# A change to a kernel

A Trainium2 kernel in raw Bass. Each change is traced through the code before it is run; then its result is given, and at the end why.

## The inputs

The reference program's inputs, by name, type and shape:

~~~text
L0_attn_a_x: float32 [4, 1024, 128]
L0_attn_a_Wqkv: float32 [384, 128]
L0_attn_a_bqkv: float32 [384]
L0_attn_a_Wo: float32 [128, 128]
L0_attn_a_bo: float32 [128]
L0_attn_b_W_in: float32 [2, 512, 128]
L0_attn_b_conv_w: float32 [2, 256, 4]
L0_attn_b_conv_b: float32 [2, 256]
L0_attn_b_W_x: float32 [2, 40, 256]
L0_attn_b_W_dt: float32 [2, 256, 8]
L0_attn_b_b_dt: float32 [2, 256]
L0_attn_b_A_log: float32 [2, 256, 16]
L0_attn_b_D: float32 [2, 256]
L0_attn_b_W_out: float32 [2, 128, 256]
L0_ffn_gate_weight: float32 [8, 128]
L0_ffn_shared_gate_up: float32 [1876, 128]
L0_ffn_shared_down: float32 [128, 938]
L0_ffn_experts_gate_up: float32 [8, 1876, 128]
L0_ffn_experts_down: float32 [8, 128, 938]
~~~

## The kernel

This version passes the check below. Parts that the changes do not touch are left out, as marked.

~~~python
from contextlib import ExitStack
import concourse.bass as bass
from concourse import mybir
import numpy as np
F32 = mybir.dt.float32
BF16 = mybir.dt.bfloat16
I32 = mybir.dt.int32
U32 = mybir.dt.uint32
ALU = mybir.AluOpType
ACT = mybir.ActivationFunctionType
AX = mybir.AxisListType
ds = bass.ds
P = 128
B, T, D = 4, 1024, 128
NT = B * T // P
# ... lines 16 to 23 left out
E, I = 8, 938
NC = -(-I // P)
# ... lines 26 to 29 left out
GU = 2 * FULL + TAIL
EXPERT = GU + NC * D
CA = 4
LODGERS = 8
SLOTS = 2 * NT + E - 1
UNROLL = 4
QUARTERS = 4
BATCH = 4
# ... lines 38 to 42 left out
NL, DI, NS, TAPS, RANK = 2, 256, 16, 4, 8
HALF = DI // P
# ... lines 45 to 50 stand in the diff
    eng.wait_ge(sem, value)
def hybrid_block_kernel(nc, a, out):
    ctx = ExitStack()
    with ctx:
# ... lines 55 to 58 left out
        X = sb("X", [P, NT * D])
        ident = sb("ident", [P, P])
        experts = sb("experts", [P, (E + 1) * EXPERT])
# ... lines 62 to 68 left out
        before = sb("before", [P, P])
# ... lines 70 to 87 left out
        def load_experts(sp):
            sp.dma_start(gateT[:], a["gateT"]).then_inc(experts_in, 16)
            for dst, name in shapes:
                sp.dma_start(dst[:], a[name]).then_inc(experts_in, 16)
            sp.dma_start(marks[:].rearrange("p k t -> p (k t)"), a["marks"]).then_inc(experts_in, 16)
# ... lines 93 to 98 stand in the diff
        spent = []
        spent_ffn = []
        shapes = [(ones_tile, "ones_tile"), (all_ones, "all_ones"), (before, "before"), (ahead, "ahead"),
                  (tile_number, "tile_number"), (tile_start, "tile_start"), (lane, "lane"), (spill, "spill")]
        EXPERTS_IN = 16 * (2 + len(shapes) + E + 1)
        def row_sums(dve, t):
# ... lines 105 to 114 stand in the diff
            dve.wait_ge(s_stats, nth * 2 - 1)
            dve.tensor_scalar(mu, mu, 0.5, None, ALU.mult)
            dve.tensor_scalar(var, var, 1.0 / D, EPS, ALU.mult, ALU.add)
            dve.scalar_tensor_tensor(gap, gap, 0.25, gap, ALU.mult, ALU.mult).then_inc(s_stats, 1)
            dve.wait_ge(s_stats, nth * 2)
            dve.tensor_tensor(var, var, gap, ALU.add).then_inc(s_var, 1)
        def inverses(dve, s_std, s_rstd, nth=1, of=whole):
            dve.wait_ge(s_std, nth)
            dve.reciprocal(of(rstd[:]), of(rstd[:])).then_inc(s_rstd, 1)
            dve.wait_ge(s_rstd, nth)
        def deviations(act, s_var, s_std, nth=1, of=whole):
            act.wait_ge(s_var, nth)
            act.activation(of(rstd[:]), of(rstd[:]), ACT.Sqrt).then_inc(s_std, 1)
        def layernorm(dve, dst, t):
            return dve.tensor_scalar(dst, X[:, ds(t * D, D)], mean[:, ds(t, 1)], rstd[:, ds(t, 1)], ALU.subtract, ALU.mult)
        def attention():
            scope = ExitStack()
            with scope:
                def tb(name, shape, dt=F32):
                    return sb(name, shape, dt, scope)
                def ts(name):
                    spent.append(sem("at_" + name, scope))
                    return spent[-1]
# ... lines 138 to 431 left out
        def ffn(n):
            scope = ExitStack()
            with scope:
                def tb(name, shape, dt=F32):
                    return sb(f"f{n}_" + name, shape, dt, scope)
                def ts(name):
                    made = sem(f"f{n}_" + name, scope)
                    if n == 0:
                        spent_ffn.append(made)
                    return made
# ... lines 442 to 457 left out
                with inner:
                    def tb(name, shape, dt=F32):
                        return sb(f"f{n}_" + name, shape, dt, inner)
# ... lines 461 to 500 left out
                    s_stats, s_var, s_std, s_rstd = ts("stats"), ts("var"), ts("std"), ts("rstd")
                    s_ln, s_turn, s_cols, s_logit = ts("ln"), ts("turn"), ts("cols"), ts("logit")
# ... lines 503 to 510 left out
                    GROUP = SEG // P
# ... lines 512 to 520 left out
                    def shared(chunk, end, groups, after=lambda g, c: None):
                        for k, g in enumerate(groups):
                            for c in range(NC):
# ... lines 524 to 529 stand in the diff
                            before(m)
                            for i in range(UNROLL):
                                body(m * UNROLL + i, i % 2, i)
# ... lines 533 to 538 left out
                    with nc.Block() as block:
                        @block.vector
                        def _(dve):
# ... lines 542 to 567 left out
                            def normalise():
                                dve.wait_ge(s_rexp, 1)
                                own(dve.tensor_reduce(red[:], probs, AX.X, ALU.add))
                                own(dve.reciprocal(red[:], red[:]))
                                own(dve.tensor_tensor(probs, probs, per_token(red[:]), ALU.mult))
# ... lines 573 to 691 left out
                            def combine(first, stop):
                                final = []
                                for j, g, w in SHARES[first:stop]:
# ... lines 695 to 697 left out
                                    ins = dve.scalar_tensor_tensor(X[:, j * D:(j + 1) * D], g[:, j, :], w[:, j:j + 1], X[:, j * D:(j + 1) * D],
# ... lines 699 to 702 left out
                                    row_sums(dve, j)
                            def beside_late(g, c):
# ... lines 705 to 710 stand in the diff
                                for j in range(NT - GROUP, NT):
                                    row_sums(dve, j)
                        @block.scalar
                        def _(act):
# ... lines 715 to 725 left out
                            def chunk(g, c, follows):
# ... lines 727 to 732 left out
                            def copy_out(g):
# ... lines 734 to 742 left out
                            def body(t, s, i):
                                if exists(t):
# ... lines 745 to 750 left out
                                    act.wait_ge(s_upB, t + 1)
                                    act.activation(gated[:, B_], GATE_B[:, 0:WB], ACT.Silu).then_inc(s_gB, 1)
# ... lines 753 to 759 stand in the diff
                            def turn(g):
                                wait(pe, s_cols, g - 1)
                                pe.wait_ge(s_ln, g + 1)
                                for i in range(GROUP):
                                    mm = pe.transpose((ta_ps, tb_ps)[g % 2][:, i * P:(i + 1) * P], rows[:, g * GROUP + i, :], ident[:])
                                mm.then_inc(s_turn, 1)
# ... lines 766 to 823 left out
                            def columns(where, rows, at, width):
                                return experts[0:rows, where + at:where + at + width] if isinstance(where, int) else experts[0:rows, ds(where + at, width)]
# ... lines 826 to 866 left out
                            if n:
                                pe.wait_ge(lodgers_in, 16 * LODGERS)
                            turn_in(0, 0)
                            pe.wait_ge(s_xS, GROUPS - LATE)
# ... lines 871 to 877 stand in the diff
                                for used in spent:
                                    sp.sem_clear(used)
# ... lines 880 to 886 left out
                            for q in range(2):
                                sp.wait_ge(s_home[q], (SLOTS + 1 - q) // 2 * 16)
                            for c in range(QUARTERS):
                                for q, g in enumerate((G0, G1)):
# ... lines 891 to 896 stand in the diff
                                    sp.wait_ge(s_sum, -(-2 * j.stop // COMBINED))
                                    if c == QUARTERS - 1:
                                        sp.wait_ge(s_xS, GROUPS)
                                    sp.dma_start(out.rearrange("(t p) d -> p t d", p=P)[:, j, :], X[:].rearrange("p (t d) -> p t d", d=D)[:, j, :]).then_inc(s_out, 16)
                                sp.wait_ge(s_out, 16 * QUARTERS)
                        @block.gpsimd
                        def _(pool):
# ... lines 904 to 934 left out
                            def turn(m):
                                found_tiles = UNROLL if not isinstance(m, int) or m < SLOTS // UNROLL else SLOTS % UNROLL
                                _, found = nc.values_load_multi_w_load_instructions(weights_at[0:1, ds(m, 1), 0:found_tiles], engines=[mybir.EngineType.Pool], min_val=0, max_val=(E - 1) * EXPERT)
                                for i, where in enumerate(found):
                                    t = m * UNROLL + i
                                    fetch(t, i % 2, where)
                                    if exists(t + 2):
                                        gather(t + 2, i % 2)
                                    if not isinstance(t, int) or t >= 2:
                                        home(t - 2, i % 2)
                            turn(0)
                            with pool.Fori(1, SLOTS // UNROLL) as m:
                                turn(m)
# ... lines 948 to 953 stand in the diff
                def tb(name, shape, dt=F32):
                    return sb("m_" + name, shape, dt, scope)
                def ts(name):
# ... lines 957 to 965 stand in the diff
                ACROSS_AT = {15: 2, 1: 5, 3: 8, 6: 11, 9: 14}
# ... lines 967 to 978 stand in the diff
                zu = tb("zu", [P, 2, 2 * HALF, SEG])
                parts = tb("parts", [3 * 32, 2, SEG], BF16)
                delta = tb("delta", [P, 2, HALF, SEG])
# ... lines 982 to 1004 stand in the diff
                rows_out = [nc.dram_tensor(f"m_rows_{k}", (2 * NS, SEG), F32, kind="Internal").ap() for k in range(2)]
                z = lambda U: zu[:, 1 - U % 2, 0:HALF, :]
                u = lambda U: zu[:, U % 2, HALF:2 * HALF, :]
                y = turned.rearrange("p (h t) -> p h t", h=HALF)
                ps = scope.enter_context(nc.psum_tensor("m_ps", [P, 8, SEG], F32))
                Y = ps[:, 0:HALF, :]
# ... lines 1011 to 1017 stand in the diff
                s_side0, s_side1, s_read0, s_read1 = ts("side0"), ts("side1"), ts("read0"), ts("read1")
                s_silu, s_rows, s_bc, s_rounded, s_less, s_parts = (ts(x) for x in ("silu", "rows", "bc", "rounded", "less", "parts"))
                s_soft, s_dt, s_dtu = ts("soft"), ts("dt"), ts("dtu")
                s_rows_out, s_b_rep, s_away, s_last, s_steps, s_shift = (ts(x) for x in ("rows_out", "b_rep", "away", "last", "steps", "shift"))
# ... lines 1022 to 1033 stand in the diff
                UNITS = lower[:LEAD] + [x for pair in zip(upper, lower[LEAD:]) for x in pair] + upper[len(lower) - LEAD:]
                N_UNITS = len(UNITS)
                STEPS = N_UNITS * NS
# ... lines 1037 to 1039 left out
                def columns_in(U, k):
                    l, s, t = UNITS[U]
                    at = PAD + t % C * SEG - HIST + k
                    return (xT if l == 0 else hT)[:, s, at:at + SEG]
# ... lines 1044 to 1052 stand in the diff
                    if V < N_UNITS:
                        uses0.append(("conv", V))
                        uses1.append(("conv", V))
# ... lines 1056 to 1065 left out
                nth0 = {use: k for k, use in enumerate(uses0)}
                nth1 = {use: k for k, use in enumerate(uses1)}
# ... lines 1068 to 1073 left out
                nth_away = {G: k for k, G in enumerate(G for G in range(STEPS) if G % NS in AWAY)}
                kept = [(U, n) for U in range(N_UNITS) if UNITS[U][2] % C < C - 1 for n in range(0, NS, 2)]
                nth_kept = {x: k for k, x in enumerate(kept)}
# ... lines 1077 to 1085 stand in the diff
                            sp.sem_clear(used)
                        for V in range(N_UNITS):
                            sp.wait_ge(s_bc, V + 1)
# ... lines 1089 to 1096 left out
                            for g in range(GROUPS):
                                Q = V * GROUPS + g
                                at = NS + g * C_GROUP
                                wait(sp, s_seen, (Q - C_RING + 1) * C_GROUP)
                                sp.dma_start(c_rep[:, Q % C_RING], rows_out[V % 2][at:at + C_GROUP, :].unsqueeze(0).to_broadcast([P, C_GROUP, SEG])).then_inc(s_c[Q % C_RING], 16)
                    @block.tensor
# ... lines 1103 to 1109 stand in the diff
                            mm.then_inc(s_side, 1)
                        def convolve(V, h, taps):
                            bank, s_side, s_read, nth = (SIDE0, s_side0, s_read0, nth0) if h == 0 else (SIDE1, s_side1, s_read1, nth1)
                            l = UNITS[V][0]
                            if taps[0] == 0:
# ... lines 1115 to 1118 left out
                                elif V:
# ... lines 1120 to 1122 left out
                                    else:
                                        pe.wait_ge(s_read1, nth1["turn", k] + 1)
                            for k in taps:
                                mm = pe.matmul(bank, conv_w[:, l, k, h * P:(h + 1) * P], columns_in(V, k), start=(k == 0), stop=(k == TAPS - 1))
                            if taps[-1] == TAPS - 1:
# ... lines 1128 to 1134 stand in the diff
                            for h in range(HALF):
                                mm = pe.matmul(SIDE1[0:XR], x_w[:, l * HALF + h, :], u(V)[:, h, :], start=(h == 0), stop=(h == HALF - 1))
# ... lines 1137 to 1145 left out
                        def gate(V, h):
                            bank, s_side, s_read, nth = (SIDE0, s_side0, s_read0, nth0) if h == 0 else (SIDE1, s_side1, s_read1, nth1)
# ... lines 1148 to 1219 left out
                        def project_out(W):
                            l = UNITS[W][0]
                            pe.wait_ge(s_y, W + 1)
                            if l < NL - 1:
                                for h in range(HALF):
                                    mm = pe.matmul(SIDE0, out_w[:, l * HALF + h, :], y[:, h, :], start=(h == 0), stop=(h == HALF - 1))
                            else:
                                for i in range(TILES):
# ... lines 1228 to 1237 stand in the diff
                        pe.wait_ge(s_w, WEIGHTS)
# ... lines 1239 to 1246 stand in the diff
                            rows_b(0, h)
                        for h in range(HALF):
# ... lines 1249 to 1255 stand in the diff
                            V, W = U + 1, U - 1
                            added = [m for m in ADDED[n] if m >= 0 or U]
# ... lines 1258 to 1299 left out
                    def _(act):
                        deviations(act, s_var, s_std)
                        def columns(k):
                            l, s, t = lower[k]
                            at = PAD + t % C * SEG
                            bank, s_side, s_read, nth = (SIDE0, s_side0, s_read0, nth0) if k < 2 else (SIDE1, s_side1, s_read1, nth1)
                            act.wait_ge(s_side, nth["turn", k] + 1)
                            act.activation(xT[:, s, at:at + SEG], bank, ACT.Copy).then_inc(s_read, 1)
                        def convolved(V, h):
                            bank, s_side, s_read, nth = (SIDE0, s_side0, s_read0, nth0) if h == 0 else (SIDE1, s_side1, s_read1, nth1)
                            lh = UNITS[V][0] * HALF + h
                            act.wait_ge(s_side, nth["conv", V] + 1)
                            act.activation(u(V)[:, h, :], bank, ACT.Identity, bias=conv_b[:, lh:lh + 1]).then_inc(s_read, 1)
# ... lines 1313 to 1319 stand in the diff
                            act.wait_ge(s_read0, nth0["gate", U] + 1)
                            act.wait_ge(s_read1, nth1["gate", U] + 1)
                            act.activation(z(U), z(U), ACT.Silu).then_inc(s_silu, 1)
                        def skipped(U):
# ... lines 1324 to 1330 stand in the diff
                        def round_high(V):
                            act.wait_ge(s_rows, V + 1)
                            wait(act, s_rows_out, 16 * V)
                            act.activation(bc[0:XR], SIDE1[0:XR], ACT.Copy).then_inc(s_bc, 1)
# ... lines 1335 to 1342 left out
                        def steps_in(V, h):
                            act.wait_ge(s_side0, nth0[f"dt{h}", V] + 1)
                            act.activation(delta[:, V % 2, h, :], SIDE0, ACT.Relu)
                            act.activation(delta_u[:, V % 2, h, :], SIDE0, ACT.Abs).then_inc(s_read0, 1)
# ... lines 1347 to 1353 stand in the diff
                            act.wait_ge(s_side, nth["gate", V] + 1)
                            act.activation(z(V)[:, h, :], bank, ACT.Copy).then_inc(s_read, 1)
# ... lines 1356 to 1376 left out
                        def scale(G):
# ... lines 1378 to 1382 left out
                            for i in range(TILES):
                                ins = act.activation(scaled[:, k % SCALED, i, :], across[:, i, :], ACT.Copy, scale=b_across[:, i * NS + n:i * NS + n + 1])
# ... lines 1385 to 1396 left out
                        def normalise(k):
                            l, s, t = lower[k]
                            act.wait_ge(s_added, k)
                            act.wait_ge(s_shift, 1)
                            for i in range(TILES):
                                j = tokens(s, t) + i
                                ins = act.activation(xn[:, i * P:(i + 1) * P], X[:, j * D:(j + 1) * D], ACT.Identity, scale=rstd[:, j:j + 1], bias=shift[:, j:j + 1])
                            ins.then_inc(s_ln, 1)
                        def keep(U, n):
# ... lines 1406 to 1427 stand in the diff
                        decays(1)
                        for h in range(HALF):
# ... lines 1430 to 1432 left out
                        scale(ACROSS[0])
                        for G in range(STEPS):
# ... lines 1435 to 1441 stand in the diff
                            if V < N_UNITS:
                                if n == Y_COPY:
                                    convolved(V, 0)
# ... lines 1445 to 1469 left out
                            if n == TURN and U + 2 < TURNS:
                                columns(U + 2)
                            if n in ACROSS_AT:
# ... lines 1473 to 1479 stand in the diff
                                    columns_b(V)
                                if n == DU_TURN:
                                    delta_u_across(V)
                            if n % 2 == 0 and ((U, n - 2) in nth_kept if n else (W, NS - 2) in nth_kept):
                                keep(*((U, n - 2) if n else (W, NS - 2)))
# ... lines 1485 to 1497 stand in the diff
                            pool.wait_ge(s_dtu, U + 1)
                            pool.wait_ge(s_b_rep, 16 * (U + 1))
                            wait(pool, s_state, (G - DECAYS + 1) * HALF)
                            pool.tensor_tensor(dA[:, n % DECAYS], delta_u[:, U % 2], b_rep[:, AWAY.index(n), :].unsqueeze(1).to_broadcast([P, HALF, SEG]), ALU.mult).then_inc(s_away, 1)
# ... lines 1502 to 1504 left out
                        for G in range(STEPS):
# ... lines 1506 to 1511 left out
                            pool.tensor_tensor(seen[:, n % SEEN], state[:, n % RING], c_rep[:, Q % C_RING, n % C_GROUP, :].unsqueeze(1).to_broadcast([P, HALF, SEG]), ALU.mult).then_inc(s_seen, 1)
                            V = U + 1
                            if n in AWAY_AT:
                                m = AWAY_AT[n] + (NS if AWAY_AT[n] < n else 0)
# ... lines 1516 to 1522 stand in the diff
                                pool.tensor_tensor(delta_u[:, V % 2], delta[:, V % 2], u(V), ALU.mult).then_inc(s_dtu, 1)
                            if n == TURN and U + 2 < TURNS:
                                add_input(U + 2)
                    @block.vector
                    def _(dve):
                        variances(dve, s_stats, s_var)
# ... lines 1529 to 1537 stand in the diff
                        def drive(G, h):
                            U, n = divmod(G, NS)
                            if n == 0:
                                dve.wait_ge(s_dtu, U + 1)
                            dve.wait_ge(s_b, nth_drive[G] * HALF + h + 1)
                            dve.tensor_tensor(PB[:, n % B_RING, h, :], delta_u[:, U % 2, h, :], PB[:, n % B_RING, h, :], ALU.mult).then_inc(s_drive, 1)
                        def scan(G, h):
# ... lines 1545 to 1559 left out
                                dve.wait_ge(s_last, nth_kept[UNITS.index((l, s, t - 1)), n // 2 * 2] + 1)
                                before_ = last[:, l, s, h, n:n + 1]
                            dve.tensor_tensor_scan(state[:, n % RING, h, :], decay_, drive_, before_, ALU.mult, ALU.add).then_inc(s_state, 1)
                        def gate_y(W):
                            dve.wait_ge(s_back, W + 1)
                            dve.wait_ge(s_silu, W + 2)
                            dve.tensor_tensor(y, z(W), SIDES, ALU.mult).then_inc(s_y, 1)
                        def add_out(W):
                            l, s, t = UNITS[W]
                            if l == NL - 1:
                                at = tokens(s, t)
                                dve.wait_ge(s_added, min(2 * t + s + 1, TURNS))
                                dve.wait_ge(s_side0, nth0["out", W] + 1)
                                dve.tensor_tensor(X[:, at * D:at * D + SEG], X[:, at * D:at * D + SEG], SIDE0, ALU.add).then_inc(s_read0, 1)
# ... lines 1574 to 1594 stand in the diff
                            if G >= RING and ((G - RING) // NS, (G - RING) % NS // 2 * 2) in nth_kept:
                                dve.wait_ge(s_last, nth_kept[(G - RING) // NS, (G - RING) % NS // 2 * 2] + 1)
# ... lines 1597 to 1623 left out
    gate, up = np.split(gate_up, 2, 2)
# ... lines 1625 to 1642 left out
    o["m_spread"] = np.repeat(np.tile(np.eye(2 * NS)[:, :NS], (3, 1)), P, 1).astype(mybir.dt.np(BF16))
    o["m_minus"] = np.tile(-np.eye(2 * NS), (3, 1)).astype(mybir.dt.np(BF16))
# ... lines 1645 to 1673 left out
~~~

## The check

Each version is built for the chip and then run in the instruction-level simulator with its race detector on. The run must end, and the outputs must be finite and agree with the reference within bounds. A version can fail by a data race, a semaphore race, a deadlock, NaN or inf, wrong values, a read of memory that it has not written, or a refusal by the build. The simulator fills memory that was never written with NaN and refuses most reads of bytes that still belong to an earlier tile.

## Change 1, to the kernel above

~~~diff
--- before.py
+++ after.py
@@ -45,6 +45,9 @@
 STREAMS = 2
 XR = 2 * NS + RANK
 SEG = 512
+PAD = 4
+WIDE = PAD + T
+DECAYS = 8
 def wait(eng, sem, value):
     if isinstance(value, int) and value <= 0:
         return
@@ -93,6 +96,18 @@
             for n in range(E, -1, -1):
                 load_expert(sp, n, experts_in)
         lodgers_in = sem("lodgers_in")
+        spare = experts[:, (E - LODGERS) * EXPERT:E * EXPERT]
+        room = [0]
+        def lodge(columns, rows=P):
+            room[0] += columns
+            return spare[0:rows, room[0] - columns:room[0]]
+        scan_xT = lodge(STREAMS * WIDE).rearrange("p (s t) -> p s t", s=STREAMS)
+        conv_w = lodge(NL * TAPS * DI).rearrange("p (l k d) -> p l k d", l=NL, k=TAPS)
+        conv_b, skip, decay = lodge(NL * HALF), lodge(NL * HALF), lodge(NL * HALF * NS)
+        xn = lodge(SEG)
+        dA = lodge(DECAYS * HALF * SEG).rearrange("p (r h t) -> p r h t", r=DECAYS, h=HALF)
+        in_wT = dA[:, 0].rearrange("p h t -> p (h t)")[:, 0:NL * DI]
+        first_weights = [(in_wT, "m_inT"), (conv_b, "m_conv_b"), (skip, "m_skip"), (decay, "m_A_log")]
         row_summed = sem("row_summed")
         s_out = sem("s_out")
         summed = [0]
@@ -105,10 +120,10 @@
             dve.bn_stats(row_stats[:, ds(t, 1), :], X[:, ds(t * D, D)]).then_inc(row_summed, 1)
         def whole(x):
             return x
-        def variances(dve, s_stats, s_var, of=whole, nth=1):
+        def variances(dve, s_stats, s_var, of=whole, nth=1, done=None):
             halves, mu, var, gap = of(row_stats[:]), of(mean[:]), of(rstd[:]), of(apart[:])
             at = lambda k: halves[..., k]
-            dve.wait_ge(row_summed, summed[0])
+            dve.wait_ge(row_summed, done or summed[0])
             dve.tensor_tensor(mu, at(1), at(4), ALU.add)
             dve.tensor_tensor(gap, at(1), at(4), ALU.subtract)
             dve.tensor_tensor(var, at(2), at(5), ALU.add).then_inc(s_stats, 1)
@@ -524,6 +539,11 @@
                                 chunk(g, c, k > 0)
                                 after(g, c)
                         end(groups[-1])
+                    FIRST_TILES = lambda x: x[:, 0:GROUP]
+                    if n == 0:
+                        s_pre, s_pads, s_first_stats, s_first_var, s_first_std, s_first_rstd, s_first_ln, s_first_turn = (
+                            ts(x) for x in ("pre", "pads", "first_stats", "first_var", "first_std", "first_rstd", "first_ln", "first_turn"))
+                        s_first_cols = ts("first_cols")
                     EARLY_GROUPS, LATE_GROUPS = range(GROUPS - LATE), range(GROUPS - LATE, GROUPS)
                     def run(fori, body, before=lambda m: None):
                         def turn(m):
@@ -705,6 +725,17 @@
                                 k = (g - LATE_GROUPS[0]) * NC + c - COMBINE_AFTER
                                 if 0 <= k * COMBINED < len(SHARES):
                                     combine(k * COMBINED, (k + 1) * COMBINED)
+                                if n == 0 and k == 2:
+                                    variances(dve, s_first_stats, s_first_var, FIRST_TILES, 1, summed[0] + GROUP)
+                                if n == 0 and k == 3:
+                                    inverses(dve, s_first_std, s_first_rstd, 1, FIRST_TILES)
+                                    dve.wait_ge(s_pre, 16 * (1 + len(first_weights)))
+                                    for t in range(GROUP):
+                                        ins = layernorm(dve, xn[:, t * P:(t + 1) * P], t)
+                                    ins.then_inc(s_first_ln, 1)
+                                if n == 0 and 4 <= k < 4 + NL:
+                                    l = k - 4
+                                    dve.tensor_tensor(conv_w[:, l], conv_w[:, l], in_wT[:, l * DI:(l + 1) * DI].unsqueeze(1).to_broadcast([P, TAPS, DI]), ALU.mult)
                             shared(chunk, end, LATE_GROUPS, beside_late)
                             if n == 0:
                                 dve.wait_ge(s_xS, GROUPS)
@@ -753,7 +784,13 @@
                                     act.activation(gated[HIGH, Z], GATE_Z, ACT.Silu).then_inc(s_gZ, 1)
                             next_columns(0, 0)
                             run(act.Fori, body)
-                            shared(chunk, copy_out, LATE_GROUPS)
+                            def beside_late(g, c):
+                                if n == 0 and (g, c) == (LATE_GROUPS[0], NC - 1):
+                                    deviations(act, s_first_var, s_first_std, 1, FIRST_TILES)
+                                if n == 0 and (g, c) == (LATE_GROUPS[1], 3):
+                                    act.wait_ge(s_first_turn, 1)
+                                    act.activation(scan_xT[:, 0, PAD:PAD + SEG], tb_ps[:], ACT.Copy).then_inc(s_first_cols, 1)
+                            shared(chunk, copy_out, LATE_GROUPS, beside_late)
                         @block.tensor
                         def _(pe):
                             pe.wait_ge(experts_in, EXPERTS_IN)
@@ -871,7 +908,13 @@
                             run(pe.Fori, body, find)
                             pe.wait_ge(s_late, 1)
                             pe.wait_ge(s_y, SLOTS)
-                            shared(chunk, end, LATE_GROUPS)
+                            def beside_late(g, c):
+                                if n == 0 and (g, c) == (LATE_GROUPS[1], 2):
+                                    pe.wait_ge(s_first_ln, 1)
+                                    for t in range(GROUP):
+                                        mm = pe.transpose(tb_ps[:, t * P:(t + 1) * P], xn[:, t * P:(t + 1) * P], ident[:])
+                                    mm.then_inc(s_first_turn, 1)
+                            shared(chunk, end, LATE_GROUPS, beside_late)
                         @block.sync
                         def _(sp):
                             if n == 0:
@@ -891,6 +934,10 @@
                                     j = slice(c * NT // QUARTERS, (c + 1) * NT // QUARTERS)
                                     sp.dma_start(g[:, j, :],
                                                  expert_out[n][q * B * T:(q + 1) * B * T, :].rearrange("(t p) d -> p t d", p=P)[:, j, :]).then_inc(s_g[c], 16)
+                                if n == 0 and c == 0:
+                                    sp.dma_start(conv_w.rearrange("p l k d -> p (l k d)"), a["m_taps"].to_broadcast([P, NL * TAPS * DI])).then_inc(s_pre, 16)
+                                    for dst, name in first_weights:
+                                        sp.dma_start(dst, a[name]).then_inc(s_pre, 16)
                             if n == 1:
                                 for c in range(QUARTERS):
                                     j = slice(c * NT // QUARTERS, (c + 1) * NT // QUARTERS)
@@ -948,6 +995,9 @@
                             turn(SLOTS // UNROLL)
                             for t in range(SLOTS - 2, SLOTS):
                                 home(t, t % 2)
+                            if n == 0:
+                                pool.wait_ge(s_pre, 16)
+                                pool.memset(scan_xT[:, :, 0:PAD], 0.0).then_inc(s_pads, 1)
         def mamba():
             scope = ExitStack()
             with scope:
@@ -957,9 +1007,7 @@
                     return sem("m_" + name, scope)
                 C = T // SEG
                 HIST = TAPS - 1
-                PAD = 4
-                WIDE = PAD + T
-                RING, DECAYS, B_RING, SEEN, C_GROUP, C_RING, SCALED = 4, 8, 2, 4, 2, 4, 2
+                RING, B_RING, SEEN, C_GROUP, C_RING, SCALED = 4, 2, 4, 2, 4, 2
                 AWAY = (4, 12)
                 AWAY_AT = {15: 4, 6: 12}
                 ACROSS = (2, 5, 8, 11, 14)
@@ -967,12 +1015,9 @@
                 TILES = SEG // P
                 DT_ROWS = RANK + 1
                 GROUPS = NS // C_GROUP
-                conv_w = tb("conv_w", [P, NL, TAPS, DI])
                 gateT_w = tb("gateT_w", [P, NL * DI])
-                conv_b = tb("conv_b", [P, NL * HALF])
                 x_w = tb("x_w", [P, NL * HALF, XR])
                 dt_w = tb("dt_w", [2 * NS + DT_ROWS, NL * DI])
-                skip = tb("skip", [P, NL * HALF])
                 out_w = tb("out_w", [P, NL * HALF, D])
                 spread = tb("spread", [3 * 32, NS * P], BF16)
                 minus = tb("minus", [3 * 32, 32], BF16)
@@ -982,23 +1027,14 @@
                 delta_u = tb("delta_u", [P, 2, HALF, SEG])
                 state = tb("state", [P, RING, HALF, SEG])
                 seen = tb("seen", [P, SEEN, HALF, SEG])
-                spare = experts[:, (E - LODGERS) * EXPERT:E * EXPERT]
-                room = [0]
-                def lodge(columns, rows=P):
-                    room[0] += columns
-                    return spare[0:rows, room[0] - columns:room[0]]
-                xT = lodge(STREAMS * WIDE).rearrange("p (s t) -> p s t", s=STREAMS)
-                hT = lodge(STREAMS * WIDE).rearrange("p (s t) -> p s t", s=STREAMS)
+                xT = scan_xT
+                hT = tb("hT", [P, STREAMS, WIDE])[:]
                 c_rep = lodge(C_RING * C_GROUP * SEG).rearrange("p (r n t) -> p r n t", r=C_RING, n=C_GROUP)
                 b_rep = lodge(len(AWAY) * SEG).rearrange("p (n t) -> p n t", n=len(AWAY))
                 shift = lodge(NT)
                 bc = lodge(SEG, 2 * NS + DT_ROWS)
-                dA = lodge(DECAYS * HALF * SEG).rearrange("p (r h t) -> p r h t", r=DECAYS, h=HALF)
-                in_wT = dA[:, 0].rearrange("p h t -> p (h t)")[:, 0:NL * DI]
                 turned = lodge(HALF * SEG)
-                xn = lodge(SEG)
                 last = lodge(NL * STREAMS * HALF * NS).rearrange("p (l s h n) -> p l s h n", l=NL, s=STREAMS, h=HALF)
-                decay = lodge(NL * HALF * NS)
                 across = lodge(TILES * DI).rearrange("p (i d) -> p i d", d=DI)
                 b_across = lodge(TILES * NS)
                 scaled = lodge(SCALED * TILES * DI).rearrange("p (r i d) -> p r i d", r=SCALED, d=DI)
@@ -1011,7 +1047,7 @@
                 PB = ps[:, HALF:HALF + B_RING * HALF, :].rearrange("p (r h) t -> p r h t", h=HALF)
                 SIDES = ps[:, 6:8, :]
                 SIDE0, SIDE1 = ps[:, 6, :], ps[:, 7, :]
-                s_w_first, s_w, s_skipped, s_zero, s_conv_w = ts("w_first"), ts("w"), ts("skipped"), ts("zeroed"), ts("conv_w")
+                s_w, s_skipped, s_zero, s_halves, s_first_dt = ts("w"), ts("skipped"), ts("zeroed"), ts("halves"), ts("first_dt")
                 s_stats, s_var, s_std, s_rstd = ts("stats"), ts("var"), ts("std"), ts("rstd")
                 s_exp_A, s_neg_A = ts("exp_A"), ts("neg_A")
                 s_ln, s_added = ts("ln"), ts("added")
@@ -1022,12 +1058,10 @@
                 s_c = [ts(f"c{r}") for r in range(C_RING)]
                 s_b, s_drive, s_decay, s_state, s_seen, s_acc = ts("b"), ts("drive"), ts("decay"), ts("state"), ts("seen"), ts("acc")
                 s_turned, s_back, s_y = ts("turned"), ts("back"), ts("y")
-                s_scaled, s_upright = ts("scaled"), ts("upright")
-                first_weights = [(in_wT, "m_inT"), (conv_b[:], "m_conv_b"), (skip[:], "m_skip"), (decay, "m_A_log")]
-                weights = [(gateT_w[:], "m_gateT"),
-                           (x_w[:].rearrange("p a r -> p (a r)"), "m_xT"), (dt_w[2 * NS:2 * NS + DT_ROWS, :], "m_dtT"),
-                           (out_w[:].rearrange("p a d -> p (a d)"), "m_outT"), (spread[:], "m_spread"), (minus[:], "m_minus")]
-                FIRST_WEIGHTS, WEIGHTS = 16 * (len(first_weights) + 1), 16 * len(weights)
+                s_scaled, s_upright, s_hT = ts("scaled"), ts("upright"), ts("hT")
+                weights = [(x_w[:].rearrange("p a r -> p (a r)"), "m_xT"), (dt_w[2 * NS:2 * NS + DT_ROWS, :], "m_dtT"), (minus[:], "m_minus"),
+                           (spread[:], "m_spread"), (gateT_w[:], "m_gateT"), (out_w[:].rearrange("p a d -> p (a d)"), "m_outT")]
+                WEIGHTS = 16 * len(weights)
                 LEAD = 3
                 lower = [(0, s, t) for t in range(B // STREAMS * C) for s in range(STREAMS)]
                 upper = [(1, s, t) for l, s, t in lower]
@@ -1044,9 +1078,9 @@
                 CONVOLVED = {15: (0, (0, 1)), 0: (0, (2, 3)), 2: (1, (0, 1, 2)), 3: (1, (3,))}
                 GATED = (10, 12)
                 Y_COPY, BACK, SILU, OUT, ROWS, DT, SOFT, SKIP, DELTA, DELTA_U, GATE, B_TURN, TURN, DU_TURN, SKIPPED = 2, 4, 4, 5, 6, (7, 8), 9, 11, 9, 11, (9, 12), 12, 13, 14, 8
-                DECAYED = [[2, 3], [5], [6], [4], [], [7, 8], [9], [10], [11], [], [13], [14, 12], [15], [], [NS], [NS + 1]]
+                DECAYED = [[2, 3], [5], [6], [4], [], [7, 8], [9], [10], [11], [], [13], [12], [14], [15], [NS], [NS + 1]]
                 ADDED = [[-2], [-1], [], [0], [1], [2], [3], [], [4], [5, 6], [7], [8], [9], [10], [11, 12], [13]]
-                uses0 = [("turn", 0), ("conv", 0), ("turn", 1), ("gate", 0), ("b", 0), ("du", 0)]
+                uses0 = [("conv", 0), ("turn", 1), ("gate", 0), ("b", 0), ("du", 0)]
                 uses1 = [("conv", 0), ("gate", 0), ("du", 0)]
                 for U in range(N_UNITS):
                     V = U + 1
@@ -1077,9 +1111,6 @@
                 with nc.Block() as block:
                     @block.sync
                     def _(sp):
-                        sp.dma_start(conv_w[:].rearrange("p l k d -> p (l k d)"), a["m_taps"].to_broadcast([P, NL * TAPS * DI])).then_inc(s_w_first, 16)
-                        for dst, name in first_weights:
-                            sp.dma_start(dst, a[name]).then_inc(s_w_first, 16)
                         for dst, name in weights:
                             sp.dma_start(dst, a[name]).then_inc(s_w, 16)
                         for used in spent_ffn:
@@ -1103,7 +1134,7 @@
                     def _(pe):
                         def turn(k):
                             bank, s_side, s_read, nth = (SIDE0, s_side0, s_read0, nth0) if k < 2 else (SIDE1, s_side1, s_read1, nth1)
-                            pe.wait_ge(s_ln, k + 1)
+                            pe.wait_ge(s_ln, k)
                             wait(pe, s_read, nth["turn", k])
                             for i in range(TILES):
                                 mm = pe.transpose(bank[:, i * P:(i + 1) * P], xn[:, i * P:(i + 1) * P], ident[:])
@@ -1128,7 +1159,8 @@
                                 mm.then_inc(s_side, 1)
                         def rows_of(V):
                             l = UNITS[V][0]
-                            pe.wait_ge(s_silu, V + 1)
+                            wait(pe, s_silu, V)
+                            pe.wait_ge(s_read0, nth0["conv", V] + 1)
                             pe.wait_ge(s_read1, nth1["conv", V] + 1)
                             if V >= 2:
                                 pe.wait_ge(s_y, V - 1)
@@ -1228,10 +1260,6 @@
                                     for h in range(HALF):
                                         mm = pe.matmul(SIDE0[:, i * P:(i + 1) * P], y[:, h, i * P:(i + 1) * P], out_w[:, l * HALF + h, :], start=(h == 0), stop=(h == HALF - 1))
                             mm.then_inc(s_side0, 1)
-                        turn(0)
-                        pe.wait_ge(s_read0, nth0["turn", 0] + 1)
-                        pe.wait_ge(s_zero, 2)
-                        pe.wait_ge(s_conv_w, 1)
                         convolve(0, 0, range(TAPS))
                         convolve(0, 1, range(TAPS))
                         turn(1)
@@ -1239,8 +1267,7 @@
                         rows_of(0)
                         pe.wait_ge(s_bc, 1)
                         for h in range(HALF):
-                            mm = pe.matmul(PB[:, 1, h, :], dt_w[2 * NS:2 * NS + DT_ROWS, h * P:(h + 1) * P], bc[2 * NS:2 * NS + DT_ROWS, :], start=True, stop=True)
-                        mm.then_inc(s_steps, 1)
+                            pe.matmul(PB[:, 1, h, :], dt_w[2 * NS:2 * NS + DT_ROWS, h * P:(h + 1) * P], bc[2 * NS:2 * NS + DT_ROWS, :], start=True, stop=True).then_inc(s_steps, 1)
                         subtract(0, 0)
                         subtract(0, 1)
                         for h in range(HALF):
@@ -1249,7 +1276,7 @@
                             gate(0, h)
                         turn_b(0)
                         turn_delta_u(0)
-                        pe.wait_ge(s_conv_w, NL)
+                        pe.wait_ge(s_hT, 1)
                         convolve(1, *CONVOLVED[NS - 1])
                         for G in range(STEPS):
                             U, n = divmod(G, NS)
@@ -1313,7 +1340,7 @@
                         def silu(V):
                             act.wait_ge(s_read0, nth0["conv", V] + 1)
                             act.wait_ge(s_read1, nth1["conv", V] + 1)
-                            both = zu[:, V % 2] if V else u(V)
+                            both = zu[:, V % 2]
                             act.activation(both, both, ACT.Silu).then_inc(s_silu, 1)
                             act.preload_act_table_set("natural_log_exp_and_others")
                         def silu_gate(U):
@@ -1324,7 +1351,8 @@
                             l = UNITS[U][0]
                             if U:
                                 act.wait_ge(s_side0, nth0["out", U - 1] + 1)
-                            act.wait_ge(s_silu, U + 1)
+                            wait(act, s_silu, U)
+                            act.wait_ge(s_read1, nth1["conv", U] + 1)
                             for h in range(HALF):
                                 ins = act.activation(y[:, h, :], u(U)[:, h, :], ACT.Copy, scale=skip[:, l * HALF + h:l * HALF + h + 1])
                             ins.then_inc(s_skipped, 1)
@@ -1347,7 +1375,7 @@
                         def soft(V):
                             act.wait_ge(s_read0, nth0["dt1", V] + 1)
                             act.activation(delta_u[:, V % 2], delta_u[:, V % 2], ACT.Exp, scale=-1.0).then_inc(s_soft, 1)
-                            act.wait_ge(s_soft, V * 2 + 1)
+                            act.wait_ge(s_soft, V * 2 - 1)
                             act.activation(delta_u[:, V % 2], delta_u[:, V % 2], ACT.Ln, bias=1.0).then_inc(s_soft, 1)
                         def gated(V, h):
                             bank, s_side, s_read, nth = (SIDE0, s_side0, s_read0, nth0) if h == 0 else (SIDE1, s_side1, s_read1, nth1)
@@ -1406,22 +1434,31 @@
                             l, s, t = UNITS[U]
                             act.wait_ge(s_state, (U * NS + n + 2) * HALF)
                             act.activation(last[:, l, s, :, n:n + 2].rearrange("p h n -> p n h"), state[:, n % RING:n % RING + 2, :, SEG - 1], ACT.Copy).then_inc(s_last, 1)
-                        columns(0)
-                        act.wait_ge(s_w_first, FIRST_WEIGHTS)
+                        act.preload_act_table_set("silu_and_others")
+                        for h, (s_side, s_read, nth) in enumerate(((s_side0, s_read0, nth0), (s_side1, s_read1, nth1))):
+                            act.wait_ge(s_side, nth["conv", 0] + 1)
+                            act.activation(u(0)[:, h, :], SIDES[:, h, :], ACT.Silu, bias=conv_b[:, h:h + 1]).then_inc(s_read, 1)
+                        act.preload_act_table_set("natural_log_exp_and_others")
                         act.activation(decay[:], decay[:], ACT.Exp).then_inc(s_exp_A, 1)
-                        for h in range(HALF):
-                            convolved(0, h)
-                        silu(0)
-                        act.wait_ge(s_zero, 2)
+                        act.wait_ge(s_zero, 1)
                         round_high(0)
-                        act.wait_ge(s_steps, 1)
-                        act.activation(delta_u[:, 0], PB[:, 1], ACT.Abs).then_inc(s_steps, 1)
-                        act.wait_ge(s_steps, 2)
-                        act.activation(delta_u[:, 0], delta_u[:, 0], ACT.Exp, scale=-1.0).then_inc(s_soft, 1)
-                        act.wait_ge(s_soft, 1)
-                        act.activation(delta_u[:, 0], delta_u[:, 0], ACT.Ln, bias=1.0).then_inc(s_soft, 1)
+                        def absolute(h):
+                            act.wait_ge(s_steps, h + 1)
+                            act.activation(delta_u[:, 0, h, :], PB[:, 1, h, :], ACT.Abs).then_inc(s_halves, 1)
+                        def exponential(h, done):
+                            act.wait_ge(s_halves, done)
+                            act.activation(delta_u[:, 0, h, :], delta_u[:, 0, h, :], ACT.Exp, scale=-1.0).then_inc(s_halves, 1)
+                        def logarithm(h, done):
+                            act.wait_ge(s_halves, done)
+                            act.activation(delta_u[:, 0, h, :], delta_u[:, 0, h, :], ACT.Ln, bias=1.0).then_inc(s_halves, 1)
+                        absolute(0)
                         round_middle(0)
+                        exponential(0, 1)
+                        absolute(1)
                         round_low(0)
+                        logarithm(0, 2)
+                        exponential(1, 3)
+                        logarithm(1, 5)
                         columns(1)
                         act.wait_ge(s_neg_A, 1)
                         decays(0)
@@ -1435,7 +1472,7 @@
                             U, n = divmod(G, NS)
                             V, W = U + 1, U - 1
                             for m in DECAYED[n]:
-                                if m not in AWAY and (m < NS or V < N_UNITS):
+                                if m != AWAY[0] and (m < NS or V < N_UNITS):
                                     decays(U * NS + m)
                             if n == Y_COPY and W >= 0:
                                 turn_y(W)
@@ -1473,7 +1510,7 @@
                                 m = ACROSS_AT[n] + (NS if ACROSS_AT[n] < n else 0)
                                 if U * NS + m < STEPS:
                                     scale(U * NS + m)
-                            if n + 1 in AWAY:
+                            if n + 1 == AWAY[0]:
                                 decays(G + 1)
                             if V < N_UNITS:
                                 if n == TURN:
@@ -1485,13 +1522,11 @@
                         turn_y(N_UNITS - 1)
                     @block.gpsimd
                     def _(pool):
-                        for pad in (xT, hT):
-                            ins = pool.memset(pad[:, :, 0:PAD], 0.0)
-                        ins.then_inc(s_zero, 1)
+                        pool.memset(hT[:, :, 0:PAD], 0.0).then_inc(s_hT, 1)
                         def add_input(k):
                             l, s, t = lower[k]
                             at = tokens(s, t) * D
-                            pool.wait_ge(s_ln, k + 1)
+                            wait(pool, s_ln, k)
                             pool.tensor_tensor(X[:, at:at + SEG], X[:, at:at + SEG], xn[:], ALU.add).then_inc(s_added, 1)
                         def drive(G):
                             U, n = divmod(G, NS)
@@ -1516,7 +1551,7 @@
                                 if U * NS + m < STEPS:
                                     drive(U * NS + m)
                             if n == DELTA and V < N_UNITS:
-                                pool.wait_ge(s_soft, V * 2 + 2)
+                                pool.wait_ge(s_soft, V * 2)
                                 pool.tensor_tensor(delta[:, V % 2], delta[:, V % 2], delta_u[:, V % 2], ALU.add).then_inc(s_dt, 1)
                             if n == DELTA_U and V < N_UNITS:
                                 pool.wait_ge(s_dt, V + 1)
@@ -1529,9 +1564,7 @@
                         inverses(dve, s_std, s_rstd)
                         def normalise(k):
                             l, s, t = lower[k]
-                            if k:
-                                dve.wait_ge(s_side0, nth0["turn", k - 1] + 1)
-                                dve.wait_ge(s_added, k)
+                            dve.wait_ge(s_added, k)
                             for i in range(TILES):
                                 ins = layernorm(dve, xn[:, i * P:(i + 1) * P], tokens(s, t) + i)
                             ins.then_inc(s_ln, 1)
@@ -1574,21 +1607,28 @@
                                 dve.wait_ge(s_read0, nth0["out", W] + 1)
                                 for i in range(TILES):
                                     row_sums(dve, at + i)
-                        normalise(0)
+                        dve.memset(bc[2 * NS:2 * NS + DT_ROWS, :], 1.0).then_inc(s_zero, 1)
+                        normalise(1)
                         dve.scalar_tensor_tensor(shift[:], mean[:], -1.0, rstd[:], ALU.mult, ALU.mult).then_inc(s_shift, 1)
-                        dve.wait_ge(s_w_first, FIRST_WEIGHTS)
-                        for l in range(NL):
-                            dve.tensor_tensor(conv_w[:, l], conv_w[:, l], in_wT[:, l * DI:(l + 1) * DI].unsqueeze(1).to_broadcast([P, TAPS, DI]), ALU.mult).then_inc(s_conv_w, 1)
-                        normalise(1)
-                        dve.memset(bc[2 * NS:2 * NS + DT_ROWS, :], 1.0).then_inc(s_zero, 1)
                         dve.wait_ge(s_exp_A, 1)
                         dve.tensor_scalar(decay[:], decay[:], -1.0, None, ALU.mult).then_inc(s_neg_A, 1)
-                        dve.wait_ge(s_soft, 2)
-                        dve.scalar_tensor_tensor(delta[:, 0], PB[:, 1], 0.0, delta_u[:, 0], ALU.max, ALU.add).then_inc(s_dt, 1)
-                        dve.wait_ge(s_dt, 1)
-                        dve.tensor_tensor(delta_u[:, 0], delta[:, 0], u(0), ALU.mult).then_inc(s_dtu, 1)
-                        for h in range(HALF):
-                            drive(0, h)
+                        def first_delta(h, done, s_done):
+                            dve.wait_ge(s_halves, done)
+                            dve.scalar_tensor_tensor(delta[:, 0, h, :], PB[:, 1, h, :], 0.0, delta_u[:, 0, h, :], ALU.max, ALU.add).then_inc(s_done, 1)
+                        def first_product(h, s_ready, ready, s_done):
+                            dve.wait_ge(s_ready, ready)
+                            dve.tensor_tensor(delta_u[:, 0, h, :], delta[:, 0, h, :], u(0)[:, h, :], ALU.mult).then_inc(s_done, 1)
+                        def first_drive(h):
+                            dve.wait_ge(s_b, h + 1)
+                            dve.tensor_tensor(PB[:, 0, h, :], delta_u[:, 0, h, :], PB[:, 0, h, :], ALU.mult).then_inc(s_drive, 1)
+                        first_delta(0, 4, s_first_dt)
+                        first_product(0, s_first_dt, 1, s_first_dt)
+                        first_delta(1, 6, s_dt)
+                        first_product(1, s_dt, 1, s_dtu)
+                        dve.wait_ge(s_first_dt, 2)
+                        first_drive(0)
+                        dve.wait_ge(s_dtu, 1)
+                        first_drive(1)
                         for G in range(STEPS):
                             U, n = divmod(G, NS)
                             wait(dve, s_seen, G - RING + 1)
~~~

### Trace

1. The hunks in order:
- Constants: `PAD`, `WIDE`, `DECAYS` move to module level.
- Setup: `spare` and `lodge` move up; `scan_xT`, `conv_w`, `conv_b`, `skip`, `decay`, `xn`, `dA`, `in_wT` are carved from experts 0 to 7.
- `variances` gains `done`.
- `ffn(0)`: nine semaphores are added, `s_pre` to `s_first_cols`.
- DVE beside the late chunks: first-tile statistics, layernorm into `xn`, `conv_w` products.
- ACT beside the late chunks: Sqrt, and a copy of `tb_ps` into `scan_xT`.
- PE beside the late chunks: four transposes into `tb_ps`.
- SP: five loads on `s_pre`. Pool: pad memset after `s_pre >= 16`.
- `mamba` storage: `hT` becomes its own tensor and the moved tiles go.
- `mamba` tables: `DECAYED`, and `uses0` without `("turn", 0)`.
- `mamba` PE: `turn` waits `s_ln >= k`; `rows_of` waits `s_silu >= V`; first-unit steps are per half.
- `mamba` ACT: unit 0 applies Silu straight from PSUM; `skipped` and `soft` thresholds drop; `s_halves` chain.
- `mamba` Pool: `s_ln` and `s_soft` thresholds drop. DVE: `normalise(0)` goes, first-unit work is per half.

2. Space. `lodge` loses `hT`, 2*1028 = 2056 columns. It gains `conv_w`, 2*4*256 = 2048, and `conv_b` and `skip`, 4 each. The net is 0. The separate tensors gain 2056 and lose 2056, so nothing grows.

3. Do the early loads overwrite routed experts still in use? SP runs `sp.wait_ge(s_home[q], (SLOTS + 1 - q) // 2 * 16)` for both q before the loop holding the new DMAs. Every slot's result is home by then, so PE has finished with experts 0 to 7. The shared expert sits at index 8, outside `spare`.

4. Which increment satisfies `pool.wait_ge(s_pre, 16)`? Five DMAs add 16 each to `s_pre`. The Trainium skill's DMA page says partial engine completions of DMAs sharing a semaphore can add up to a threshold, so no particular load is known to have landed. The memset touches only the pads, which no load writes, and any increment at all proves SP passed the home waits. The bytes are safe. Whether the detector objects to the ambiguous threshold stays open as a possible C. DVE waits the full 16 * 5 before using weights.

5. Does `summed[0] + GROUP` make DVE wait on its own future? The body of `row_sums` is only the `bn_stats`, so `summed` moves in unseen lines. If it still holds the count before this FFN, the wait asks for four new sums. There are two shares per tile, and k = 2 comes after three combines, so a large enough `COMBINED` settles it. Its value is left out; nothing printed makes this a fault.

6. Late chain across engines: DVE variance (k = 2), ACT `deviations` after the first late group's last chunk, DVE inverse and layernorm (k = 3), PE transposes at the second group's c = 2, ACT copy at c = 3. `COMBINE_AFTER` is left out, so the margin cannot be counted. The data edges are explicit: `s_first_var`, `s_first_std`, `s_first_ln`, `s_first_turn`. The `conv_w` products at k = 4 and 5 follow the `s_pre` wait on DVE.

7. `s_pads` and `s_first_cols` have no printed wait. Their consumer, `convolve(0, 0, ...)`, lies in the next `nc.Block()`. The existing `spent_ffn` clears also rely on the boundary between blocks, so no fault is derived here.

8. `s_ln` now counts from `normalise(1)`. `turn(1)` waits 1, and `add_input(0)` waits nothing, using `xn` from the FFN. `normalise(1)` waits `s_added >= 1`, so `xn` is not overwritten before Pool has read it. In `uses0`, conv 0 is 0 and turn 1 is 1, matching the two first `s_side0` increments.

9. `s_halves` in issue order: abs 0 gives 1, exp 0 gives 2, abs 1 gives 3, log 0 gives 4, exp 1 gives 5, log 1 gives 6. Waits 1, 2, 3, 5 on ACT and 4, 6 on DVE each name the right producer. `s_soft` loses unit 0's two increments; its waits become V*2-1 and V*2, which fits V = 1 giving 1 then 2.

10. `s_silu` loses an increment too. Before, `silu(0)` ended in `.then_inc(s_silu, 1)`. After, unit 0 uses `act.activation(u(0)[:, h, :], SIDES[:, h, :], ACT.Silu, ...).then_inc(s_read, 1)`, which adds nothing to `s_silu`. So `silu(V)` brings the count to V rather than V+1. `rows_of` (`wait(pe, s_silu, V)`) and `skipped` (`wait(act, s_silu, U)`) are shifted. Is every other waiter shifted?

11. `gate_y` is in no hunk and keeps `dve.wait_ge(s_silu, W + 2)`. Old numbering: `both = zu[:, V % 2]` holds u(V) and z(V-1), so z(W) is ready after `silu(W + 1)`, at count W+2. New numbering: the same event gives W+1, and the wait asks for one more.

12. First and middle trips. `gate_y(0)`, in unit 1, asks for 2, and `silu(2)`, in the same unit at `SILU` = 4, supplies it. `gate_y(W)` asks for W+2, supplied by `silu(W + 2)` in unit W+1. `silu` waits only on `s_read0` and `s_read1` for the conv, so these trips appear merely late.

13. Last trip. `N_UNITS` is 2 layers * 4 * 2 = 16: `lower` has B // STREAMS * C * STREAMS = 2*2*2 = 8 units and `upper` 8. `silu(1)` to `silu(15)` give 15. z(15) has no following unit, so `silu_gate(15)` supplies the last increment: 16. The old run reached 17, exactly what `gate_y(15)` needs, which confirms a single `silu_gate`. The new maximum is 16, while `gate_y(15)` waits for 17.

14. Could another line supply it? The printed incrementers are `silu` and `silu_gate`. The call of `silu_gate` is unseen, but the old thresholds V+1 and W+2 fit one call at the end. The stall spreads: DVE never increments `s_y` to 16, PE's `project_out(15)` waits `pe.wait_ge(s_y, W + 1)` for ever, and the second FFN never begins.

15. Remaining: `DECAYED` moves decay 12 to step n = 11 on ACT, and the exclusion becomes `m != AWAY[0]`, so 12 is issued once and 4 through `n + 1 == AWAY[0]`. The first-half drives wait `s_first_dt >= 2` and `s_dtu >= 1`, each after its product.

16. Weighing: the `s_pre` threshold of 16 is a possible semaphore complaint that comes earlier in time, but it carries no wrong bytes. The unshifted `W + 2` leaves one wait short by one on every schedule. The forecast is a hang at the last unit's gate.

Verdict before the run: it deadlocks (chance of passing: 5 in 100).

### Result

The version failed with a semaphore race.

~~~text
SemaphoreRace: Pool (I-5363) waits for semaphore $183 f0_pre >= 16, which can be met by SP (I-4989) (incremented it to 16) and also by SP (I-4993) (incremented it to 80): on hardware the wait may pass after either.
~~~

## Trying a fix

Step 4 names this fault: `pool.wait_ge(s_pre, 16)` is Pool's I-5363 on $183 `f0_pre`; SP's I-4989 counts to 16, I-4993 to 80. Only the full 80 names all five loads. Steps 10 to 14 hold too: `gate_y` must wait W + 1.

~~~diff
--- before.py
+++ after.py
@@ -997,5 +997,5 @@
                                 home(t, t % 2)
                             if n == 0:
-                                pool.wait_ge(s_pre, 16)
+                                pool.wait_ge(s_pre, 16 * (1 + len(first_weights)))
                                 pool.memset(scan_xT[:, :, 0:PAD], 0.0).then_inc(s_pads, 1)
         def mamba():
@@ -1596,5 +1596,5 @@
                         def gate_y(W):
                             dve.wait_ge(s_back, W + 1)
-                            dve.wait_ge(s_silu, W + 2)
+                            dve.wait_ge(s_silu, W + 1)
                             dve.tensor_tensor(y, z(W), SIDES, ALU.mult).then_inc(s_y, 1)
                         def add_out(W):
~~~

At 80 the Pool wait counts all five increments, and none is left to race. The loads need nothing from this memset, so no cycle arises. `gate_y(15)` now asks for 16, the printed maximum, and `gate_y(0)` for 1, which `silu(1)` supplies. No space changes. The risk lies in left-out lines: another unshifted wait on `s_silu`, or how decay counts follow `DECAYED`. A pass is more likely than not. Chance of passing: 77 in 100.

The patched version passed the check.

The run confirms that the version with both edits passes; it was not run on a chip. It tested neither edit alone, so the hang that `W + 1` addresses is shown by the count, not by a run. The 80 settles the threshold but adds more order than the memset needs: no load touches the pads. It gives up the freedom to clear them while the remaining loads are in flight.

## Why change 1 failed

A wait that counts DMA increments is refused when an increment that it did not count is ordered neither after the wait nor after the increments that it counted. The message reports this for 16: nothing orders the later loads' increments after the first load's, and SP issues those loads without waiting for Pool. The Trainium skill's DMA page gives the hardware ground: DMAs in flight finish independently. Before the change, the printed wait on these loads asked for their full total, `FIRST_WEIGHTS`, and the pad memset waited on no load. On a chip any increment would do, since SP is past its `s_home` waits; that reading was not run.

The trace in hindsight. Step 4 found the place, counted the five loads and cited the right page. It then tested only whether bytes could be harmed and left "Whether the detector objects" open. The check lists "a semaphore race" as a failure in itself, so an ambiguous threshold was enough.

Step 16 then ranked this as merely possible, below the hang. The ambiguity exists on every schedule, and this wait stands in `ffn(0)`, before any `gate_y`.

Steps 10 to 14 appear sound by the printed incrementers. The failing run stopped earlier, so that hang was not run, and the patched version does not have it. Step 15 misdescribes `DECAYED`: decay 12 was already issued at n = 11, through `n + 1 in AWAY`, and the change only moves it earlier within that step, while 14 and 15 each move one step later.

To carry over. When a change adds a wait on a semaphore that several DMAs in flight share, check that every increment left out of the threshold is ordered after the wait or after the increments that it counts. Where neither holds, as for these five loads, a threshold below the full total is refused as a semaphore race even where the guarded bytes are safe.
